# A change to a kernel

A Trainium2 kernel in raw Bass. Each change is traced through the code before it is run; then its result is given, and at the end why.

## The inputs

From the reference program:

~~~python
kernel_name = 'mk_gnn_ffn_d1_gnn_r16_15f1ed'
~~~

The reference program's inputs, by name, type and shape:

~~~text
x: float32 [3125, 256]
src: int32 [50000]
dst: int32 [50000]
L0_gnn_W: float32 [256, 2048]
L0_gnn_att_src: float32 [8, 256]
L0_gnn_att_dst: float32 [8, 256]
L0_gnn_bias: float32 [256]
L0_ffn_router_w: float32 [8, 256]
L0_ffn_w1: float32 [8, 256, 256]
L0_ffn_b1: float32 [8, 256]
L0_ffn_w2: float32 [8, 256, 256]
L0_ffn_b2: float32 [8, 256]
~~~

## The kernel

This version passes the check below. Parts that the changes do not touch are left out, as marked.

~~~python
from contextlib import ExitStack
import concourse.bass as bass
from concourse import mybir
F32 = mybir.dt.float32
I32 = mybir.dt.int32
U32 = mybir.dt.uint32
U8 = mybir.dt.uint8
ALU = mybir.AluOpType
ACT = mybir.ActivationFunctionType
AX_X = mybir.AxisListType.X
P = 128
BIG = 1e30
LN_EPS = 1e-5
SOFTMAX_EPS = 1e-16
NEG_SLOPE = 0.2
RSQRT_MAGIC = float(0x5F3759DF)
NEWTON_STEPS = 3
STAGE2_LINKS = 6
INV_SQRT_LINKS = 4 + 3 * NEWTON_STEPS
CHUNKS = 16
HOME = 32
UNIT = 4
SPREAD = 24
OVER = SPREAD - UNIT
SLOTS = HOME + OVER
HOMES = P // HOME
G_RING = 16
HALF = 8
A_RING = 8
GROUP = 4
ACC_RING = 4
UNROLL = 5
def gat_moe_kernel(nc, x, src, dst, W, att_src, att_dst, gnn_bias, router_w, w1, b1, w2, b2, out):
    N, D = x.shape
    E = src.shape[0]
    H, C = att_src.shape
    NX = router_w.shape[0]
    TILES = -(-N // P)
    FULL = N // P
    LAST = N - FULL * P
    EC = E // CHUNKS
    BLK = P - 3
    KB = EC // BLK
    NB = E // BLK
    NS = TILES * HOMES
# ... lines 46 to 48 left out
    BANK = 512 // (UNIT * H)
    MAX_PLACE = (ACC_RING - 1) * 2 * BANK + HOME // UNIT - 1
    assert MAX_PLACE < 128 and UNIT == 4 and BANK == 16
    ROW = D + H
    node_table = nc.dram_tensor("node_table", [TILES * P, ROW], F32).ap()
    edge_rows = nc.dram_tensor("edge_rows", [CHUNKS, KB, P, D], F32).ap()
    agg_table = nc.dram_tensor("agg_table", [TILES, P, 2 * H * P], F32).ap()
    with ExitStack() as ctx:
        def sb(name, shape, dt=F32):
            return ctx.enter_context(nc.sbuf_tensor(name, shape, dt))
        def sem(name):
            return ctx.enter_context(nc.semaphore(name))
        x_all = sb("x_all", [P, TILES, D])
        W_sb = sb("W_sb", [P, 2, H * C])
        expert_w = sb("expert_w", [P, 2, NX * 2 * D])
# ... lines 64 to 66 left out
        lo_hotT = [expert_w[:, 0, (1 + j) * HALF * P:(1 + j) * HALF * P + HALF * BLK] for j in range(2)]
        hi_picked = expert_w[0:BLK, 1, 0:HALF * TILES * H].rearrange("p (c n) -> p c n", c=HALF)
        hi_hot = expert_w[0:BLK, 1, 2048:2048 + HALF * TILES].rearrange("p (c n) -> p c n", c=HALF)
        reach_junk = expert_w[:, 1, 2560:2560 + NB]
        first_home_bc = expert_w[:, 1, 3072:3072 + NB]
        last_home_bc = expert_w[:, 1, 3584:3584 + NB]
        alpha = sb("alpha", [BLK, NB, H])
        dst_f = sb("dst_f", [BLK, NB])
        dst_rel = sb("dst_rel", [BLK, NB])
# ... lines 76 to 80 left out
        node_ids = sb("node_ids", [P, TILES * P])
        ident = sb("ident", [P, P])
        first_i = sb("first_i", [1, NB], I32)
        last_i = sb("last_i", [1, NB], I32)
# ... lines 85 to 87 left out
        home_f = sb("home_f", [1, NB])
# ... lines 89 to 95 left out
        ones_row = sb("ones_row", [1, P])
# ... lines 97 to 100 left out
        va = sb("va", [P, 2, 2 * H])
# ... lines 102 to 107 left out
        SC = EC + 2
        work = sb("work", [P, 5 * SC])
        edges_i = work[0:2 * CHUNKS, 0:EC].bitcast(I32)
        edges_f = work[0:2 * CHUNKS, SC:SC + EC]
        att_bc = work[:, 2 * SC:2 * SC + 2 * H * C].rearrange("p (a n) -> p a n", a=2)
        att_junk = work[:, 2 * SC + 2 * H * C:2 * SC + 2 * H * C + C]
        ids_i = work[:, 4 * SC:4 * SC + TILES * P // 2].bitcast(I32)
        o = 2 * SC + 2 * H * C + C
        row_tmp = work[0:1, o:o + NB].bitcast(I32)
        first_f = work[0:1, o + NB:o + 2 * NB]
        last_home_f = work[0:1, o + 2 * NB:o + 3 * NB]
        extra_sum = work[0:1, o + 3 * NB:o + 4 * NB + 1]
        assert o + 4 * NB + 1 <= 4 * SC
        extra_f = chain_rows[0:1, 0:NB]
        buf_E = work[:, 0:EC]
        buf_keep = work[:, SC:SC + EC + 1]
        buf_reset = work[:, 2 * SC:2 * SC + EC + 1]
        buf_F = work[:, 3 * SC:3 * SC + EC]
        buf_B = work[:, 4 * SC:4 * SC + EC]
        dst_scan_f = work[:, 3 * SC:3 * SC + EC + 2]
        dst_scan_i = work[:, 4 * SC:4 * SC + EC + 2].bitcast(I32)
        got_rows = [work[:, 3 * SC + j * HALF * ROW:3 * SC + (j + 1) * HALF * ROW].rearrange("p (s d) -> p s d", s=HALF)
                    for j in range(2)]
        o = 0
# ... lines 132 to 147 left out
        stats = sb("stats", [P, TILES, 6])
        mean = sb("mean", [P, TILES])
        rstd = sb("rstd", [P, TILES])
        half = sb("half", [P, TILES])
        inv_tmp = sb("inv_tmp", [P, TILES])
        ring1 = sb("ring1", [P, 2 * UNROLL * D])
        xn = [ring1[:, j * D:(j + 1) * D] for j in range(UNROLL)]
        xnT = [ring1[:, (UNROLL + j) * D:(UNROLL + j + 1) * D] for j in range(UNROLL)]
        carry = ring1[:, 0:4 * HOME * H].rearrange("p (s k d h) -> p s k d h", s=2, k=2, h=H)
        o1 = 4 * HOME * H
        hot = ring1[0:BLK, o1:o1 + A_RING * SPREAD].rearrange("p (s d) -> p s d", s=A_RING)
# ... lines 159 to 168 left out
        cols = sb("cols", [P, 8])
# ... lines 170 to 176 left out
        banks = ctx.enter_context(nc.psum_tensor("banks", [P, 8, 512], F32))
        bank = [banks[:, j, :] for j in range(8)]
# ... lines 179 to 182 left out
        in_x, in_edges, in_att, in_W, in_weights, in_small, in_scan = (
            sem("in_x"), sem("in_edges"), sem("in_att"), sem("in_W"), sem("in_weights"), sem("in_small"), sem("in_scan"))
        in_ends = sem("in_ends")
        dve_chain, pool_chain, act_chain = sem("dve_chain"), sem("pool_chain"), sem("act_chain")
        dve_mark, pool_mark = sem("dve_mark"), sem("pool_mark")
        consts_ready = sem("consts_ready")
        scan_read = sem("scan_read")
        x_pad = sem("x_pad")
        edges_ready = sem("edges_ready")
        edgesT_done, idx_ready = sem("edgesT_done"), sem("idx_ready")
        va_ready = sem("va_ready")
        xn_ready, xnT_done, xnT_ready, score_done, score_copied = (
            sem("xn_ready"), sem("xnT_done"), sem("xnT_ready"), sem("score_done"), sem("score_copied"))
        xn_stored = [sem(f"xn_stored{j}") for j in range(UNROLL)]
        tables_stored = sem("tables_stored")
        scan_pad = sem("scan_pad")
        idx_staged = sem("idx_staged")
# ... lines 200 to 202 left out
        lo_ready, loT_done, loT_ready = sem("lo_ready"), sem("loT_done"), sem("loT_ready")
# ... lines 204 to 208 left out
        home_row_ready, home_bc_done, step_cols_ready, step_row_done = (
            sem("home_row_ready"), sem("home_bc_done"), sem("step_cols_ready"), sem("step_row_done"))
# ... lines 211 to 226 left out
        scan_dst = dst.rearrange("(c j) -> c j", c=CHUNKS)
        block = ctx.enter_context(nc.Block())
        @block.sync
        def _(sp):
            sp.dma_start(edges_i[0:CHUNKS, :], src.rearrange("(c j) -> c j", c=CHUNKS)).then_inc(in_edges, 16)
            sp.dma_start(edges_i[CHUNKS:, :], scan_dst).then_inc(in_edges, 16)
            sp.wait_ge(x_pad, 1)
            sp.dma_start(x_all[:, 0:FULL, :], x[0:FULL * P, :].rearrange("(t p) d -> p t d", p=P)).then_inc(in_x, 16)
            sp.dma_start(x_all[0:LAST, FULL, :], x[FULL * P:N, :]).then_inc(in_x, 16)
            sp.dma_start(W_sb[:, :, :], W.rearrange("(k p) n -> p k n", p=P)).then_inc(in_W, 16)
            for a, att in enumerate((att_src, att_dst)):
                sp.dma_start(att_bc[:, a, :], att.rearrange("h c -> (h c)").partition_broadcast(P)).then_inc(in_att, 16)
            for row, at in ((first_i, 0), (last_i, BLK - 1)):
                sp.dma_start(row[:, :], dst.rearrange("(a b j) -> a b j", a=1, j=BLK)[:, :, at],
                             allow_slow_non_contiguous=True).then_inc(in_ends, 16)
            sp.dma_start(bias_bc[:, :], gnn_bias.partition_broadcast(P)).then_inc(in_small, 16)
            sp.dma_start(b2_sb[:, :], b2).then_inc(in_small, 16)
            for k in range(2):
                sp.dma_start(router_sb[:, k, :], router_w[:, k * P:(k + 1) * P].rearrange("e p -> p e"),
                             allow_slow_non_contiguous=True).then_inc(in_small, 16)
                sp.dma_start(b1_sb[:, :, k], b1[:, k * P:(k + 1) * P].rearrange("e p -> p e"),
                             allow_slow_non_contiguous=True).then_inc(in_small, 16)
            sp.wait_ge(scan_pad, 2)
            for h in range(H):
                r = h * CHUNKS
                sp.dma_start(dst_scan_i[r:r + CHUNKS, 1:EC + 1], scan_dst).then_inc(in_scan, 16)
                sp.dma_start(dst_scan_i[r + 1:r + CHUNKS, 0:1], scan_dst[0:CHUNKS - 1, EC - 1:EC],
                             allow_slow_non_contiguous=True).then_inc(in_scan, 16)
                sp.dma_start(dst_scan_i[r:r + CHUNKS - 1, EC + 1:EC + 2], scan_dst[1:CHUNKS, 0:1],
                             allow_slow_non_contiguous=True).then_inc(in_scan, 16)
            with sp.Fori(0, TILES // UNROLL) as i:
                for j in range(UNROLL):
                    sp.wait_ge(xn_ready, i * UNROLL + (j + 1))
                    sp.dma_start(node_table[:, 0:D].rearrange("(t p) d -> t p d", p=P)[bass.ds(i * UNROLL + j, 1), :, :]
                                 .rearrange("t p d -> (t p) d"), xn[j][:, :]).then_inc(xn_stored[j], 16)
            sp.wait_ge(score_copied, TILES)
            sp.dma_start(node_table[:, D:].rearrange("(t p) h -> p t h", p=P), score_all[:, :, 0:H]).then_inc(tables_stored, 16)
            with sp.Fori(0, KB) as k:
                for j in range(2):
# ... lines 266 to 283 left out
            def load_agg(j, n):
                sp.wait_ge(stage_out[j], (n + 1) * 16)
                sp.dma_start(aggt[j].rearrange("p m n -> p (m n)"),
                             agg_table[bass.ds(n * 2 + j, 1), :, :].rearrange("t p n -> (t p) n")).then_inc(agg_in[j], 16)
            def store_out(j, n):
                sp.wait_ge(y_free, (n * 2 + (j + 1)) * NX + 3)
                sp.dma_start(out[bass.ds((n * 2 + j) * P, P), :], res[j][:, :]).then_inc(out_stored[j], 16)
# ... lines 291 to 308 left out
        def _(pool):
            count = [0]
            def link(ins):
                count[0] += 1
                ins.then_inc(pool_chain, 1)
                pool.wait_ge(pool_chain, count[0])
            pool.memset(x_all[:, FULL, :], 0.0).then_inc(x_pad, 1)
            link(pool.memset(ident[:, :], 0.0))
            pool.affine_select(out=ident[:, :], in_=ident[:, :], compare_op=ALU.not_equal, fill=1.0, base=0,
                               pattern=[[-1, P]], channel_multiplier=1).then_inc(consts_ready, 1)
            link(pool.iota(expert_ids_i[:, :], pattern=[[1, NX]], base=0, channel_multiplier=0))
            pool.tensor_copy(expert_ids[:, :], expert_ids_i[:, :]).then_inc(consts_ready, 1)
            link(pool.iota(home_ids_i[:, :], pattern=[[0, 1]], base=0, channel_multiplier=1))
            pool.tensor_copy(home_ids[:, :], home_ids_i[:, :]).then_inc(consts_ready, 1)
            HALF_IDS = TILES * P // 2
            for n in range(2):
                link(pool.iota(ids_i[:, 0:HALF_IDS], pattern=[[1, HALF_IDS]], base=n * HALF_IDS, channel_multiplier=0))
                link(pool.tensor_copy(node_ids[:, n * HALF_IDS:(n + 1) * HALF_IDS], ids_i[:, 0:HALF_IDS]))
            pool.memset(dst_scan_i[:, 0:1], -1).then_inc(scan_pad, 1)
            pool.memset(dst_scan_i[:, EC + 1:EC + 2], -1).then_inc(scan_pad, 1)
            pool.wait_ge(idx_ready, 1)
            pool.wait_ge(tables_stored, 16)
            for j in range(UNROLL):
                pool.wait_ge(xn_stored[j], 16 * (TILES // UNROLL))
            pool.wait_ge(scan_read, 1)
            with pool.Fori(0, KB) as k:
                for j in range(2):
                    pool.wait_ge(rows_stored[j], k * 16)
# ... lines 337 to 350 left out
            def alphas(b, blocks, width):
                return alpha[:, bass.ds(b, blocks), :].unsqueeze(2).to_broadcast([BLK, blocks, width, H])
# ... lines 353 to 372 left out
            with pool.Fori(0, NB // G_RING) as i:
# ... lines 374 to 378 left out
                with pool.Else():
                    for slot in range(G_RING):
# ... lines 381 to 384 left out
                        with pool.If(more > 0):
                            with pool.Fori(0, more) as d:
# ... lines 387 to 398 left out
                                pool.wait_ge(extra_hot_ready, n + 1)
                                pool.wait_ge(acc_free, at + d + 1)
                                pool.wait_ge(acc_free2, at + d + 1)
                                pool.tensor_tensor(
                                    extra[:, bass.ds(n % 2, 1), :].rearrange("p o (d h) -> p o d h", h=H),
# ... lines 404 to 406 left out
        def _(pe):
            pe.wait_ge(consts_ready, 2)
            pe.wait_ge(edges_ready, 1)
            for k in range(KB):
                m = pe.transpose(bank[k // 16][0:BLK, (k % 16) * 32:(k % 16) * 32 + 32],
                                 edges_f[:, k * BLK:(k + 1) * BLK], ident[0:32, 0:32])
            m.then_inc(edgesT_done, 1)
            pe.wait_ge(va_ready, 1)
            with pe.Fori(0, TILES // UNROLL) as i:
                for j in range(UNROLL):
                    pe.wait_ge(xn_ready, i * UNROLL + (j + 1))
                    pe.wait_ge(score_copied, i * UNROLL)
                    pe.transpose(bank[2 + j][:, 0:P], xn[j][:, 0:P], ident[:, :])
                    pe.transpose(bank[2 + j][:, P:D], xn[j][:, P:D], ident[:, :]).then_inc(xnT_done, 1)
                for j in range(UNROLL):
                    pe.wait_ge(xnT_ready, i * UNROLL + (j + 1))
                    for k in range(2):
                        m = pe.matmul(bank[2 + j][:, D:D + 2 * H], xnT[j][:, k * P:(k + 1) * P], va[:, k, :],
                                      start=(k == 0), stop=(k == 1))
                    m.then_inc(score_done, 1)
            pe.wait_ge(home_row_ready, 1)
            for to, row in ((0, first_f), (1, home_f), (7, last_home_f)):
                m = pe.matmul(bank[to][:, 0:NB], ones_row[0:1, :], row[0:1, :], start=True, stop=True)
            m.then_inc(home_bc_done, 1)
            pe.wait_ge(step_cols_ready, 1)
            pe.transpose(bank[1][0:1, 0:P], step_cols[:, 0:1], ident[:, :]).then_inc(step_row_done, 1)
            pe.wait_ge(steps_ready, 1)
            pe.wait_ge(score_copied, TILES)
            def turn_lo(j, n):
                pe.wait_ge(lo_ready, n + 1)
                pe.wait_ge(loT_ready, n)
                for c in range(HALF):
                    m = pe.transpose(bank[c // 4][:, (c % 4) * P:(c % 4) * P + BLK], lo_hot[:, c, :], ident[0:BLK, 0:BLK])
                m.then_inc(loT_done, 1)
            def pick_lo(j, n):
                pe.wait_ge(loT_ready, n + 1)
                pe.wait_ge(hi_read, n)
                for c in range(HALF):
                    m = pe.matmul(bank[2 + c // 2][0:BLK, (c % 2) * TILES * H:(c % 2 + 1) * TILES * H],
                                  lo_hotT[j][:, c * BLK:(c + 1) * BLK], score_all[:, :, H:2 * H], start=True, stop=True)
                m.then_inc(hi_done, 1)
# ... lines 448 to 474 left out
            def add_block(at, slot):
                for k in range(2):
                    m = pe.matmul(units[:, bass.ds(at + k * BANK, SPREAD // UNIT), :],
                                  rows[0:BLK, slot, k * P:(k + 1) * P],
                                  spread[:, slot % A_RING, :].rearrange("p (q n) -> p q n", n=UNIT * H),
                                  start=False, stop=True, skip_group_check=True)
                    m.then_inc(progress if k else block_done, 1)
# ... lines 482 to 517 left out
            def project(j, n):
                pe.wait_ge(agg_in[j], (n + 1) * 16)
                for k in range(2):
                    for h in range(H):
                        m = pe.matmul(bank[0][:, 0:C], aggt[j][:, k * H + h, :], W_sb[:, k, h * C:(h + 1) * C],
                                      start=(k == 0 and h == 0), stop=(k == 1 and h == H - 1))
                m.then_inc(proj_done, 1)
            def turn_tn(j, t):
                pe.wait_ge(tn_ready, t + 1)
                for k in range(2):
                    m = pe.transpose(bank[1][:, k * P:(k + 1) * P], tn[j][:, k * P:(k + 1) * P], ident[:, :])
                m.then_inc(tr_done, 1)
            def router(j, t):
                pe.wait_ge(tT_ready, t + 1)
                for k in range(2):
                    m = pe.matmul(bank[1][:, D:D + NX], tT[j][:, k, :], router_sb[:, k, :], start=(k == 0), stop=(k == 1))
                m.then_inc(logit_done, 1)
            def turn_comb(j, t):
                pe.wait_ge(comb_ready, t + 1)
                pe.transpose(bank[1][0:NX, 384:384 + P], comb[j][:, :], ident[:, :]).then_inc(combT_done, 1)
            def bias_mix(t):
                pe.wait_ge(combT_ready, t + 1)
                pe.matmul(bank[1][:, 0:D], combT[:, :], b2_sb[:, :], start=True, stop=True).then_inc(b2_done, 1)
            def up(j, e):
                for f in range(2):
                    for k in range(2):
                        m = pe.matmul(h_bank[e % 3][:, f * P:(f + 1) * P], w1_sb[:, e, k, f * P:(f + 1) * P],
                                      tT[j][:, k, :], start=(k == 0), stop=(k == 1))
                m.then_inc(hT_done, 1)
            def down(j, e, t):
                pe.wait_ge(h_ready, t * NX + (e + 1))
                pe.wait_ge(y_free, t * NX + ((2, 3, 1)[e] if e < 3 else e + 1))
                for f in range(2):
                    m = pe.matmul(y_bank[e % 3][:, 0:D], h_sb[e % 3][:, f, :], w2_sb[:, e, f, :],
                                  start=(f == 0), stop=(f == 1))
                m.then_inc(y_done, 1)
# ... lines 554 to 595 left out
            def copy_lo(j, n):
                act.wait_ge(loT_done, n + 1)
                for q in range(2):
                    c = act.copy(lo_hotT[j][:, q * 4 * BLK:(q + 1) * 4 * BLK].rearrange("p (c n) -> p c n", c=4),
                                 bank[q].rearrange("p (c n) -> p c n", c=4)[:, :, 0:BLK])
                c.then_inc(loT_ready, 1)
# ... lines 602 to 617 left out
            def tile_out(j, n):
                for v in range(HOMES):
                    at = (n * 2 + j) * HOMES + v
                    last = act.value_load(steps_to[0:1, bass.ds(at, 1)], min_val=0, max_val=2 * NB + NS)
                    act.wait_ge(progress, last)
                    act.copy(carry[:, v % 2, :, 0:OVER, :], sums[:, v, :, HOME:SLOTS, :]).then_inc(carried, 1)
                    act.wait_ge(summed, at + 1)
                    act.copy(bank[2 * v][:, 0:SLOTS * H], zeros[:, 0:1].to_broadcast([P, SLOTS * H])).then_inc(acc_free, 1)
                act.dma_start(agg_table[bass.ds(n * 2 + j, 1), :, :].rearrange("t p n -> (t p) n"),
                              stage[j].rearrange("p m n -> p (m n)")).then_inc(stage_out[j], 16)
# ... lines 628 to 632 left out
            def turn(j, t):
                act.wait_ge(tr_done, t + 1)
                act.copy(tT[j][:, :, :], bank[1][:, 0:D].rearrange("p (k n) -> p k n", k=2)).then_inc(tT_ready, 1)
            def route(j, t):
                act.wait_ge(shift_ready, t + 1)
                act.activation(small[j][:, 8:8 + NX], bank[1][:, D:D + NX], ACT.Exp, bias=small[j][:, 0:1],
                               accum_out=small[j][:, 1:2]).then_inc(exp_ready, 1)
            def mix(t):
                act.wait_ge(combT_done, t + 1)
                act.copy(combT[:, :], bank[1][0:NX, 384:384 + P]).then_inc(combT_ready, 1)
            def gelus(e, t):
                act.wait_ge(hT_done, t * NX + (e + 1))
                for f in range(2):
                    g = act.activation(h_sb[e % 3][:, f, :], h_bank[e % 3][:, f * P:(f + 1) * P], ACT.Gelu,
                                       bias=b1_sb[:, e, f:f + 1])
                g.then_inc(h_ready, 1)
            def tile(j, n, ahead):
                t = n * 2 + j
                for e in range(NX):
                    gelus(e, t)
                    if ahead and e == 3:
                        turn(1 - j, t + 1)
                    if ahead and e == 4:
                        route(1 - j, t + 1)
                if ahead:
                    mix(t + 1)
# ... lines 659 to 666 left out
        def _(dve):
            count = [0]
            def link(ins):
                count[0] += 1
                ins.then_inc(dve_chain, 1)
                dve.wait_ge(dve_chain, count[0])
            link(dve.memset(zeros[:, :], 0.0))
            def inv_sqrt(chained, y, var, t, half_v):
                chained(dve.tensor_scalar(half_v, var, LN_EPS, None, ALU.add))
                chained(dve.tensor_single_scalar(t.bitcast(I32), half_v.bitcast(I32), 1, op=ALU.arith_shift_right))
                chained(dve.tensor_scalar(y.bitcast(I32), t.bitcast(I32), -1.0, RSQRT_MAGIC, ALU.mult, ALU.add))
                chained(dve.tensor_scalar(half_v, half_v, -0.5, None, ALU.mult))
                for _ in range(NEWTON_STEPS):
                    chained(dve.tensor_tensor(t, y, y, ALU.mult))
                    chained(dve.tensor_tensor(t, t, half_v, ALU.mult))
                    chained(dve.scalar_tensor_tensor(y, t, 1.5, y, ALU.add, ALU.mult))
            link(dve.memset(ones_row[:, :], 1.0))
            link(dve.memset(src_k[:, :, :], 0))
            link(dve.memset(dst_k[:, :, :], 0))
            dve.wait_ge(in_edges, 32)
            dve.tensor_copy(edges_f, edges_i).then_inc(edges_ready, 1)
            dve.wait_ge(in_x, 32)
            with dve.Fori(0, TILES) as t:
                dve.bn_stats(stats[:, bass.ds(t, 1), :].rearrange("p t s -> p (t s)"),
                             x_all[:, bass.ds(t, 1), :].rearrange("p t d -> p (t d)")).then_inc(dve_chain, 1)
            count[0] += TILES
            dve.wait_ge(dve_chain, count[0])
            link(dve.tensor_tensor(mean[:, :], stats[:, :, 1], stats[:, :, 4], ALU.add))
            link(dve.tensor_scalar(mean[:, :], mean[:, :], 0.5, None, ALU.mult))
            link(dve.tensor_tensor(half[:, :], stats[:, :, 1], stats[:, :, 4], ALU.subtract))
            link(dve.tensor_scalar(half[:, :], half[:, :], 0.5, None, ALU.mult))
            link(dve.tensor_tensor(half[:, :], half[:, :], half[:, :], ALU.mult))
            link(dve.tensor_tensor(rstd[:, :], stats[:, :, 2], stats[:, :, 5], ALU.add))
            link(dve.scalar_tensor_tensor(rstd[:, :], rstd[:, :], 1.0 / D, half[:, :], ALU.mult, ALU.add))
            inv_sqrt(link, rstd[:, :], rstd[:, :], half[:, :], inv_tmp[:, :])
            dve.wait_ge(in_att, 32)
            dve.wait_ge(in_W, 16)
            for a in range(2):
                for k in range(2):
                    for h in range(H):
                        link(dve.tensor_tensor_reduce(out=att_junk, in0=W_sb[:, k, h * C:(h + 1) * C],
                                                      in1=att_bc[:, a, h * C:(h + 1) * C], scale=1.0, scalar=0.0,
                                                      op0=ALU.mult, op1=ALU.add,
                                                      accum_out=va[:, k, a * H + h:a * H + h + 1]))
            dve.sem_inc(va_ready, 1)
            with dve.Fori(0, TILES // UNROLL) as i:
                for j in range(UNROLL):
                    dve.wait_ge(xn_stored[j], i * 16)
                    dve.wait_ge(xnT_done, i * UNROLL)
                    dve.tensor_scalar(xn[j][:, :].unsqueeze(1), x_all[:, bass.ds(i * UNROLL + j, 1), :],
                                      mean[:, bass.ds(i * UNROLL + j, 1)], rstd[:, bass.ds(i * UNROLL + j, 1)],
                                      ALU.subtract, ALU.mult).then_inc(xn_ready, 1)
            dve.wait_ge(edgesT_done, 1)
            for n, (k0, k1) in enumerate(((0, 16), (16, KB))):
                v = bank[n][0:BLK, 0:(k1 - k0) * 32].rearrange("p (k c) -> p k c", c=32)
# ... lines 722 to 729 left out
            link(dve.tensor_copy(dst_hi[:, :, :], dst_k[:, :, :]))
            dve.wait_ge(in_ends, 32)
            link(dve.tensor_single_scalar(row_tmp[:, :], first_i[:, :], ACC_RING * HOME - 1, op=ALU.bitwise_and))
            link(dve.tensor_single_scalar(row_tmp[:, :], row_tmp[:, :], 2, op=ALU.arith_shift_right))
# ... lines 734 to 758 left out
            link(dve.tensor_reduce(far_f[:, 1, :], extra_f[:, :].rearrange("p (i b) -> p i b", b=G_RING), AX_X, ALU.max))
            link(dve.tensor_tensor(far_f[:, 0, :], far_f[:, 0, :], far_f[:, 1, :], ALU.add))
            link(dve.tensor_copy(far[:, :], far_f[:, 0, :]))
            dve.wait_ge(consts_ready, 3)
            dve.wait_ge(home_bc_done, 1)
            link(dve.scalar_tensor_tensor(dst_rel[:, :], bank[0][0:BLK, 0:NB], -1.0, dst_f[:, :], ALU.mult, ALU.add))
            link(dve.tensor_scalar(reach_junk[0:BLK, :], dst_rel[:, :], float(SPREAD), None, ALU.is_ge))
# ... lines 766 to 776 left out
            dve.wait_ge(step_row_done, 1)
            dve.tensor_copy(steps_to[:, :], bank[1][0:1, 0:P]).then_inc(steps_ready, 1)
            dve.wait_ge(in_scan, 16 * 3 * H)
            link(dve.tensor_copy(dst_scan_f, dst_scan_i))
            link(dve.tensor_tensor(buf_keep, dst_scan_f[:, 0:EC + 1], dst_scan_f[:, 1:EC + 2], ALU.is_equal))
            dve.sem_inc(scan_read, 1)
            link(dve.tensor_scalar(buf_reset, buf_keep, 1.0, BIG, ALU.subtract, ALU.mult))
            link(dve.tensor_reduce(cols[:, 2:3], buf_keep[:, 0:EC], AX_X, ALU.min))
            link(dve.tensor_reduce(cols[:, 3:4], buf_keep[:, 1:EC + 1], AX_X, ALU.min))
            link(dve.tensor_scalar(cols[:, 4:6], cols[:, 2:4], 1.0, BIG, ALU.subtract, ALU.mult))
            def one_hot_lo(k, j, n):
                dve.wait_ge(loT_done, n)
                dve.tensor_tensor(lo_hot[:, :, :], node_ids[0:BLK, 0:P].unsqueeze(1).to_broadcast([BLK, HALF, P]),
                                  dst_lo[:, bass.ds(k, 1), j * HALF:(j + 1) * HALF].rearrange("p o c -> p (o c)")
                                  .unsqueeze(2).to_broadcast([BLK, HALF, P]), ALU.is_equal).then_inc(lo_ready, 1)
            def pick_hi(k, j, l):
                l(dve.tensor_tensor(hi_hot[:, :, :], node_ids[0:BLK, 0:TILES].unsqueeze(1).to_broadcast([BLK, HALF, TILES]),
                                    dst_hi[:, bass.ds(k, 1), j * HALF:(j + 1) * HALF].rearrange("p o c -> p (o c)")
                                    .unsqueeze(2).to_broadcast([BLK, HALF, TILES]), ALU.is_equal))
                dve.wait_ge(hi_done, k * 2 + (j + 1))
                for q in range(HALF // 2):
                    m = dve.tensor_tensor(
                        hi_picked[:, 2 * q:2 * q + 2, :].rearrange("p c (t h) -> p c t h", h=H),
                        bank[2 + q][0:BLK, 0:2 * TILES * H].rearrange("p (c t h) -> p c t h", c=2, h=H),
                        hi_hot[:, 2 * q:2 * q + 2, :].unsqueeze(3).to_broadcast([BLK, 2, TILES, H]), ALU.mult)
                m.then_inc(hi_read, 1)
                dve.wait_ge(hi_read, k * 2 + (j + 1))
                l(dve.tensor_reduce(score_d[j][:, :, :], hi_picked[:, :, :].rearrange("p c (t h) -> p c h t", h=H),
                                    AX_X, ALU.add))
            def edge_score(k, j, l):
                dve.wait_ge(got[j], k * (16 * HALF) + 16 * HALF)
                dve.tensor_tensor(edge_z[:, :, :], got_rows[j][0:BLK, :, D:ROW], score_d[j][:, :, :], ALU.add)\
                    .then_inc(got_used[j], 1)
                dve.wait_ge(got_used[j], k + 1)
                if j == 0:
                    dve.wait_ge(edgeT_done, k)
                l(dve.scalar_tensor_tensor(
                    edge_e[:, :].rearrange("p (h c) -> p c h", h=H)[:, j * HALF:(j + 1) * HALF, :], edge_z[:, :, :],
                    NEG_SLOPE, edge_z[:, :, :], ALU.mult, ALU.max))
# ... lines 816 to 819 left out
            with dve.Fori(0, KB) as k:
                at = [0]
                def link_k(ins):
                    at[0] += 1
                    ins.then_inc(dve_chain, 1)
                    dve.wait_ge(dve_chain, k * STAGE2_LINKS + (base + at[0]))
                one_hot_lo(k + 1, 0, k * 2 + 2)
                pick_hi(k, 1, link_k)
                edge_score(k, 0, link_k)
                one_hot_lo(k + 1, 1, k * 2 + 3)
                pick_hi(k + 1, 0, link_k)
                edge_score(k, 1, link_k)
                dve.sem_inc(edge_ready, 1)
                assert at[0] == STAGE2_LINKS
            count[0] += KB * STAGE2_LINKS
            dve.wait_ge(edge_copied, KB)
            for j in range(2):
                dve.wait_ge(rows_stored[j], 16 * KB)
            turn = [0]
            def chained_scan(res_v, data0, data1, all_keep, op0, op1, init, back):
# ... lines 840 to 844 left out
                link(dve.tensor_copy(cols[:, 1:2], all_keep))
                dve.tensor_copy(cols[:, 0:1], end).then_inc(col_ready, 1)
                dve.wait_ge(row_done, n + 1)
                link(dve.tensor_copy(chain_rows[0:1, 0:2 * P], bank[0][0:1, 0:2 * P]))
# ... lines 849 to 880 left out
            def tile_sums(j, n):
                dve.wait_ge(stage_out[j], n * 16)
                for v in range(HOMES):
                    dve.wait_ge(carried, (n * 2 + j) * HOMES + (v + 1))
                    dve.tensor_tensor(stage[j].rearrange("p (k h) n -> p k n h", k=2)[:, :, v * HOME:(v + 1) * HOME, :],
                                      sums[:, v, :, 0:HOME, :], carry[:, (v + 1) % 2, :, :, :], ALU.add).then_inc(summed, 1)
                    dve.wait_ge(summed, (n * 2 + j) * HOMES + (v + 1))
                    dve.memset(bank[2 * v + 1][:, 0:SLOTS * H], 0.0).then_inc(acc_free2, 1)
# ... lines 889 to 898 left out
            def linker(t, at):
                k = [at]
                def link_t(ins, nop_after=False):
                    k[0] += 1
                    ins.then_inc(dve_chain, 1)
                    dve.wait_ge(dve_chain, t * per_tile + (start + k[0]))
                    if nop_after:
                        dve.sem_inc(dve_mark, 1)
                link_t.count = k
                return link_t
            def normalise(j, t):
                l = linker(t, 0)
                s = small[j]
                dve.wait_ge(proj_done, t + 1)
                l(dve.scalar_tensor_tensor(y1[j][:, :].unsqueeze(1), bank[0][:, 0:D].unsqueeze(1), 1.0 / H,
                                           x_all[:, bass.ds(t, 1), :], ALU.mult, ALU.add))
                l(dve.bn_stats(s[:, 40:46], y1[j][:, :]), True)
                l(dve.bn_aggr(s[:, 46:48], s[:, 40:46]))
                inv_sqrt(l, s[:, 48:49], s[:, 47:48], s[:, 66:67], s[:, 67:68])
                dve.tensor_scalar(tn[j][:, :], y1[j][:, :], s[:, 46:47], s[:, 48:49], ALU.subtract, ALU.mult)\
                    .then_inc(tn_ready, 1)
                assert l.count[0] == head_links
# ... lines 921 to 940 left out
            def begin(j, t, n):
                l = linker(t, head_links + route_links)
                dve.wait_ge(out_stored[j], n * 16)
                l(dve.tensor_tensor(res[j][:, :], y1[j][:, :], tn[j][:, :], ALU.add))
                dve.wait_ge(b2_done, t + 1)
                l(dve.tensor_tensor(res[j][:, :], res[j][:, :], bank[1][:, 0:D], ALU.add))
            def mix(j, t, e):
                dve.wait_ge(y_done, t * NX + (e + 1))
                dve.scalar_tensor_tensor(res[j][:, :], y_bank[e % 3][:, 0:D], comb[j][:, e:e + 1], res[j][:, :],
                                         ALU.mult, ALU.add).then_inc(y_free, 1)
                if e < NX - 1:
                    dve.wait_ge(y_free, t * NX + (e + 4))
            def tile(j, n, ahead):
                t = n * 2 + j
                if ahead:
                    normalise(1 - j, t + 1)
                for e in range(NX):
                    mix(j, t, e)
                    if ahead and e == 2:
                        route(1 - j, t + 1)
                if ahead:
                    begin(1 - j, t + 1, n + j)
# ... lines 963 to 969 left out
_INS = ['x', 'src', 'dst', 'L0_gnn_W', 'L0_gnn_att_src', 'L0_gnn_att_dst', 'L0_gnn_bias', 'L0_ffn_router_w',
        'L0_ffn_w1', 'L0_ffn_b1', 'L0_ffn_w2', 'L0_ffn_b2']
def kernel(**inputs):
# ... lines 973 to 978 left out
    for name in _INS:
        a = _np.ascontiguousarray(inputs[name])
        arrays[f"in_{name}"] = a
        args.append(nc.dram_tensor(f"in_{name}", a.shape, _mybir.dt.from_np(a.dtype), kind="ExternalInput").ap())
    args.append(nc.dram_tensor("out_0", inputs['x'].shape, _mybir.dt.float32, kind="ExternalOutput").ap())
# ... lines 984 to 987 left out
~~~

## The check

Each version is built for the chip and then run in the instruction-level simulator with its race detector on. The run must end, and the outputs must be finite and agree with the reference within bounds. A version can fail by a data race, a semaphore race, a deadlock, NaN or inf, wrong values, a read of memory that it has not written, or a refusal by the build. The simulator fills memory that was never written with NaN and refuses most reads of bytes that still belong to an earlier tile.

## Change 1, to the kernel above

~~~diff
--- before.py
+++ after.py
@@ -15,7 +15,7 @@
 NEG_SLOPE = 0.2
 RSQRT_MAGIC = float(0x5F3759DF)
 NEWTON_STEPS = 3
-STAGE2_LINKS = 6
+STAGE2_LINKS = 8
 INV_SQRT_LINKS = 4 + 3 * NEWTON_STEPS
 CHUNKS = 16
 HOME = 32
@@ -67,9 +67,9 @@
         lo_hotT = [expert_w[:, 0, (1 + j) * HALF * P:(1 + j) * HALF * P + HALF * BLK] for j in range(2)]
         hi_picked = expert_w[0:BLK, 1, 0:HALF * TILES * H].rearrange("p (c n) -> p c n", c=HALF)
         hi_hot = expert_w[0:BLK, 1, 2048:2048 + HALF * TILES].rearrange("p (c n) -> p c n", c=HALF)
-        reach_junk = expert_w[:, 1, 2560:2560 + NB]
-        first_home_bc = expert_w[:, 1, 3072:3072 + NB]
-        last_home_bc = expert_w[:, 1, 3584:3584 + NB]
+        stage1 = expert_w[:, :, :].rearrange("p a n -> p (a n)")
+        xn = stage1[:, 0:TILES * D].rearrange("p (t d) -> p t d", d=D)
+        reach_junk, first_home_bc, last_home_bc = (stage1[:, TILES * D + n * NB:TILES * D + (n + 1) * NB] for n in range(3))
         alpha = sb("alpha", [BLK, NB, H])
         dst_f = sb("dst_f", [BLK, NB])
         dst_rel = sb("dst_rel", [BLK, NB])
@@ -109,23 +109,25 @@
         work = sb("work", [P, 5 * SC])
         edges_i = work[0:2 * CHUNKS, 0:EC].bitcast(I32)
         edges_f = work[0:2 * CHUNKS, SC:SC + EC]
-        att_bc = work[:, 2 * SC:2 * SC + 2 * H * C].rearrange("p (a n) -> p a n", a=2)
-        att_junk = work[:, 2 * SC + 2 * H * C:2 * SC + 2 * H * C + C]
-        ids_i = work[:, 4 * SC:4 * SC + TILES * P // 2].bitcast(I32)
-        o = 2 * SC + 2 * H * C + C
-        row_tmp = work[0:1, o:o + NB].bitcast(I32)
-        first_f = work[0:1, o + NB:o + 2 * NB]
-        last_home_f = work[0:1, o + 2 * NB:o + 3 * NB]
-        extra_sum = work[0:1, o + 3 * NB:o + 4 * NB + 1]
-        assert o + 4 * NB + 1 <= 4 * SC
+        o = 3 * SC
+        att_bc = work[:, o:o + 2 * H * C].rearrange("p (a n) -> p a n", a=2)
+        o += 2 * H * C
+        att_junk = work[:, o:o + C]
+        o += C
+        ids_i = work[:, o:o + TILES * P // 2].bitcast(I32)
+        assert o + TILES * P // 2 <= 5 * SC
+        o = TILES * D
+        row_tmp = stage1[0:1, o:o + NB].bitcast(I32)
+        first_f = stage1[0:1, o + NB:o + 2 * NB]
+        last_home_f = stage1[0:1, o + 2 * NB:o + 3 * NB]
+        extra_sum = stage1[0:1, o + 3 * NB:o + 4 * NB + 1]
         extra_f = chain_rows[0:1, 0:NB]
         buf_E = work[:, 0:EC]
         buf_keep = work[:, SC:SC + EC + 1]
         buf_reset = work[:, 2 * SC:2 * SC + EC + 1]
         buf_F = work[:, 3 * SC:3 * SC + EC]
         buf_B = work[:, 4 * SC:4 * SC + EC]
-        dst_scan_f = work[:, 3 * SC:3 * SC + EC + 2]
-        dst_scan_i = work[:, 4 * SC:4 * SC + EC + 2].bitcast(I32)
+        dst_scan = work[:, 2 * SC:2 * SC + EC + 2].bitcast(I32)
         got_rows = [work[:, 3 * SC + j * HALF * ROW:3 * SC + (j + 1) * HALF * ROW].rearrange("p (s d) -> p s d", s=HALF)
                     for j in range(2)]
         o = 0
@@ -151,8 +153,7 @@
         half = sb("half", [P, TILES])
         inv_tmp = sb("inv_tmp", [P, TILES])
         ring1 = sb("ring1", [P, 2 * UNROLL * D])
-        xn = [ring1[:, j * D:(j + 1) * D] for j in range(UNROLL)]
-        xnT = [ring1[:, (UNROLL + j) * D:(UNROLL + j + 1) * D] for j in range(UNROLL)]
+        xnT = [ring1[:, j * D:(j + 1) * D] for j in range(UNROLL)]
         carry = ring1[:, 0:4 * HOME * H].rearrange("p (s k d h) -> p s k d h", s=2, k=2, h=H)
         o1 = 4 * HOME * H
         hot = ring1[0:BLK, o1:o1 + A_RING * SPREAD].rearrange("p (s d) -> p s d", s=A_RING)
@@ -186,14 +187,13 @@
         dve_chain, pool_chain, act_chain = sem("dve_chain"), sem("pool_chain"), sem("act_chain")
         dve_mark, pool_mark = sem("dve_mark"), sem("pool_mark")
         consts_ready = sem("consts_ready")
-        scan_read = sem("scan_read")
         x_pad = sem("x_pad")
         edges_ready = sem("edges_ready")
         edgesT_done, idx_ready = sem("edgesT_done"), sem("idx_ready")
         va_ready = sem("va_ready")
         xn_ready, xnT_done, xnT_ready, score_done, score_copied = (
             sem("xn_ready"), sem("xnT_done"), sem("xnT_ready"), sem("score_done"), sem("score_copied"))
-        xn_stored = [sem(f"xn_stored{j}") for j in range(UNROLL)]
+        xn_stored = sem("xn_stored")
         tables_stored = sem("tables_stored")
         scan_pad = sem("scan_pad")
         idx_staged = sem("idx_staged")
@@ -230,15 +230,15 @@
         def _(sp):
             sp.dma_start(edges_i[0:CHUNKS, :], src.rearrange("(c j) -> c j", c=CHUNKS)).then_inc(in_edges, 16)
             sp.dma_start(edges_i[CHUNKS:, :], scan_dst).then_inc(in_edges, 16)
+            for row, at in ((first_i, 0), (last_i, BLK - 1)):
+                sp.dma_start(row[:, :], dst.rearrange("(a b j) -> a b j", a=1, j=BLK)[:, :, at],
+                             allow_slow_non_contiguous=True).then_inc(in_ends, 16)
             sp.wait_ge(x_pad, 1)
             sp.dma_start(x_all[:, 0:FULL, :], x[0:FULL * P, :].rearrange("(t p) d -> p t d", p=P)).then_inc(in_x, 16)
             sp.dma_start(x_all[0:LAST, FULL, :], x[FULL * P:N, :]).then_inc(in_x, 16)
             sp.dma_start(W_sb[:, :, :], W.rearrange("(k p) n -> p k n", p=P)).then_inc(in_W, 16)
             for a, att in enumerate((att_src, att_dst)):
                 sp.dma_start(att_bc[:, a, :], att.rearrange("h c -> (h c)").partition_broadcast(P)).then_inc(in_att, 16)
-            for row, at in ((first_i, 0), (last_i, BLK - 1)):
-                sp.dma_start(row[:, :], dst.rearrange("(a b j) -> a b j", a=1, j=BLK)[:, :, at],
-                             allow_slow_non_contiguous=True).then_inc(in_ends, 16)
             sp.dma_start(bias_bc[:, :], gnn_bias.partition_broadcast(P)).then_inc(in_small, 16)
             sp.dma_start(b2_sb[:, :], b2).then_inc(in_small, 16)
             for k in range(2):
@@ -249,16 +249,15 @@
             sp.wait_ge(scan_pad, 2)
             for h in range(H):
                 r = h * CHUNKS
-                sp.dma_start(dst_scan_i[r:r + CHUNKS, 1:EC + 1], scan_dst).then_inc(in_scan, 16)
-                sp.dma_start(dst_scan_i[r + 1:r + CHUNKS, 0:1], scan_dst[0:CHUNKS - 1, EC - 1:EC],
+                sp.dma_start(dst_scan[r:r + CHUNKS, 1:EC + 1], scan_dst).then_inc(in_scan, 16)
+                sp.dma_start(dst_scan[r + 1:r + CHUNKS, 0:1], scan_dst[0:CHUNKS - 1, EC - 1:EC],
                              allow_slow_non_contiguous=True).then_inc(in_scan, 16)
-                sp.dma_start(dst_scan_i[r:r + CHUNKS - 1, EC + 1:EC + 2], scan_dst[1:CHUNKS, 0:1],
+                sp.dma_start(dst_scan[r:r + CHUNKS - 1, EC + 1:EC + 2], scan_dst[1:CHUNKS, 0:1],
                              allow_slow_non_contiguous=True).then_inc(in_scan, 16)
             with sp.Fori(0, TILES // UNROLL) as i:
-                for j in range(UNROLL):
-                    sp.wait_ge(xn_ready, i * UNROLL + (j + 1))
-                    sp.dma_start(node_table[:, 0:D].rearrange("(t p) d -> t p d", p=P)[bass.ds(i * UNROLL + j, 1), :, :]
-                                 .rearrange("t p d -> (t p) d"), xn[j][:, :]).then_inc(xn_stored[j], 16)
+                sp.wait_ge(xn_ready, i * UNROLL + UNROLL)
+                sp.dma_start(node_table[:, 0:D].rearrange("(t p) d -> p t d", p=P)[:, bass.ds(i * UNROLL, UNROLL), :],
+                             xn[:, bass.ds(i * UNROLL, UNROLL), :]).then_inc(xn_stored, 16)
             sp.wait_ge(score_copied, TILES)
             sp.dma_start(node_table[:, D:].rearrange("(t p) h -> p t h", p=P), score_all[:, :, 0:H]).then_inc(tables_stored, 16)
             with sp.Fori(0, KB) as k:
@@ -313,6 +312,8 @@
                 ins.then_inc(pool_chain, 1)
                 pool.wait_ge(pool_chain, count[0])
             pool.memset(x_all[:, FULL, :], 0.0).then_inc(x_pad, 1)
+            pool.memset(dst_scan[:, 0:1], -1).then_inc(scan_pad, 1)
+            pool.memset(dst_scan[:, EC + 1:EC + 2], -1).then_inc(scan_pad, 1)
             link(pool.memset(ident[:, :], 0.0))
             pool.affine_select(out=ident[:, :], in_=ident[:, :], compare_op=ALU.not_equal, fill=1.0, base=0,
                                pattern=[[-1, P]], channel_multiplier=1).then_inc(consts_ready, 1)
@@ -324,13 +325,11 @@
             for n in range(2):
                 link(pool.iota(ids_i[:, 0:HALF_IDS], pattern=[[1, HALF_IDS]], base=n * HALF_IDS, channel_multiplier=0))
                 link(pool.tensor_copy(node_ids[:, n * HALF_IDS:(n + 1) * HALF_IDS], ids_i[:, 0:HALF_IDS]))
-            pool.memset(dst_scan_i[:, 0:1], -1).then_inc(scan_pad, 1)
-            pool.memset(dst_scan_i[:, EC + 1:EC + 2], -1).then_inc(scan_pad, 1)
+            pool.sem_inc(consts_ready, 1)
             pool.wait_ge(idx_ready, 1)
             pool.wait_ge(tables_stored, 16)
-            for j in range(UNROLL):
-                pool.wait_ge(xn_stored[j], 16 * (TILES // UNROLL))
-            pool.wait_ge(scan_read, 1)
+            pool.wait_ge(xn_stored, 16 * (TILES // UNROLL))
+            pool.wait_ge(va_ready, 1)
             with pool.Fori(0, KB) as k:
                 for j in range(2):
                     pool.wait_ge(rows_stored[j], k * 16)
@@ -411,23 +410,26 @@
                 m = pe.transpose(bank[k // 16][0:BLK, (k % 16) * 32:(k % 16) * 32 + 32],
                                  edges_f[:, k * BLK:(k + 1) * BLK], ident[0:32, 0:32])
             m.then_inc(edgesT_done, 1)
-            pe.wait_ge(va_ready, 1)
-            with pe.Fori(0, TILES // UNROLL) as i:
+            pe.wait_ge(home_row_ready, 1)
+            for to, row in ((0, first_f), (1, home_f), (7, last_home_f)):
+                m = pe.matmul(bank[to][:, 0:NB], ones_row[0:1, :], row[0:1, :], start=True, stop=True)
+            m.then_inc(home_bc_done, 1)
+            for i in range(TILES // UNROLL):
                 for j in range(UNROLL):
-                    pe.wait_ge(xn_ready, i * UNROLL + (j + 1))
-                    pe.wait_ge(score_copied, i * UNROLL)
-                    pe.transpose(bank[2 + j][:, 0:P], xn[j][:, 0:P], ident[:, :])
-                    pe.transpose(bank[2 + j][:, P:D], xn[j][:, P:D], ident[:, :]).then_inc(xnT_done, 1)
+                    n = i * UNROLL + j
+                    pe.wait_ge(xn_ready, n + 1)
+                    if i:
+                        pe.wait_ge(score_copied, n + 1 - UNROLL)
+                    pe.transpose(bank[2 + j][:, 0:P], xn[:, n, 0:P], ident[:, :])
+                    pe.transpose(bank[2 + j][:, P:D], xn[:, n, P:D], ident[:, :]).then_inc(xnT_done, 1)
+                if i == 0:
+                    pe.wait_ge(va_ready, 1)
                 for j in range(UNROLL):
                     pe.wait_ge(xnT_ready, i * UNROLL + (j + 1))
                     for k in range(2):
                         m = pe.matmul(bank[2 + j][:, D:D + 2 * H], xnT[j][:, k * P:(k + 1) * P], va[:, k, :],
                                       start=(k == 0), stop=(k == 1))
                     m.then_inc(score_done, 1)
-            pe.wait_ge(home_row_ready, 1)
-            for to, row in ((0, first_f), (1, home_f), (7, last_home_f)):
-                m = pe.matmul(bank[to][:, 0:NB], ones_row[0:1, :], row[0:1, :], start=True, stop=True)
-            m.then_inc(home_bc_done, 1)
             pe.wait_ge(step_cols_ready, 1)
             pe.transpose(bank[1][0:1, 0:P], step_cols[:, 0:1], ident[:, :]).then_inc(step_row_done, 1)
             pe.wait_ge(steps_ready, 1)
@@ -685,37 +687,6 @@
             link(dve.memset(dst_k[:, :, :], 0))
             dve.wait_ge(in_edges, 32)
             dve.tensor_copy(edges_f, edges_i).then_inc(edges_ready, 1)
-            dve.wait_ge(in_x, 32)
-            with dve.Fori(0, TILES) as t:
-                dve.bn_stats(stats[:, bass.ds(t, 1), :].rearrange("p t s -> p (t s)"),
-                             x_all[:, bass.ds(t, 1), :].rearrange("p t d -> p (t d)")).then_inc(dve_chain, 1)
-            count[0] += TILES
-            dve.wait_ge(dve_chain, count[0])
-            link(dve.tensor_tensor(mean[:, :], stats[:, :, 1], stats[:, :, 4], ALU.add))
-            link(dve.tensor_scalar(mean[:, :], mean[:, :], 0.5, None, ALU.mult))
-            link(dve.tensor_tensor(half[:, :], stats[:, :, 1], stats[:, :, 4], ALU.subtract))
-            link(dve.tensor_scalar(half[:, :], half[:, :], 0.5, None, ALU.mult))
-            link(dve.tensor_tensor(half[:, :], half[:, :], half[:, :], ALU.mult))
-            link(dve.tensor_tensor(rstd[:, :], stats[:, :, 2], stats[:, :, 5], ALU.add))
-            link(dve.scalar_tensor_tensor(rstd[:, :], rstd[:, :], 1.0 / D, half[:, :], ALU.mult, ALU.add))
-            inv_sqrt(link, rstd[:, :], rstd[:, :], half[:, :], inv_tmp[:, :])
-            dve.wait_ge(in_att, 32)
-            dve.wait_ge(in_W, 16)
-            for a in range(2):
-                for k in range(2):
-                    for h in range(H):
-                        link(dve.tensor_tensor_reduce(out=att_junk, in0=W_sb[:, k, h * C:(h + 1) * C],
-                                                      in1=att_bc[:, a, h * C:(h + 1) * C], scale=1.0, scalar=0.0,
-                                                      op0=ALU.mult, op1=ALU.add,
-                                                      accum_out=va[:, k, a * H + h:a * H + h + 1]))
-            dve.sem_inc(va_ready, 1)
-            with dve.Fori(0, TILES // UNROLL) as i:
-                for j in range(UNROLL):
-                    dve.wait_ge(xn_stored[j], i * 16)
-                    dve.wait_ge(xnT_done, i * UNROLL)
-                    dve.tensor_scalar(xn[j][:, :].unsqueeze(1), x_all[:, bass.ds(i * UNROLL + j, 1), :],
-                                      mean[:, bass.ds(i * UNROLL + j, 1)], rstd[:, bass.ds(i * UNROLL + j, 1)],
-                                      ALU.subtract, ALU.mult).then_inc(xn_ready, 1)
             dve.wait_ge(edgesT_done, 1)
             for n, (k0, k1) in enumerate(((0, 16), (16, KB))):
                 v = bank[n][0:BLK, 0:(k1 - k0) * 32].rearrange("p (k c) -> p k c", c=32)
@@ -759,6 +730,36 @@
             link(dve.tensor_reduce(far_f[:, 1, :], extra_f[:, :].rearrange("p (i b) -> p i b", b=G_RING), AX_X, ALU.max))
             link(dve.tensor_tensor(far_f[:, 0, :], far_f[:, 0, :], far_f[:, 1, :], ALU.add))
             link(dve.tensor_copy(far[:, :], far_f[:, 0, :]))
+            dve.wait_ge(in_x, 32)
+            with dve.Fori(0, TILES // UNROLL) as i:
+                for j in range(UNROLL):
+                    dve.bn_stats(stats[:, bass.ds(i * UNROLL + j, 1), :].rearrange("p t s -> p (t s)"),
+                                 x_all[:, bass.ds(i * UNROLL + j, 1), :].rearrange("p t d -> p (t d)")).then_inc(dve_chain, 1)
+            count[0] += TILES
+            dve.wait_ge(dve_chain, count[0])
+            link(dve.tensor_tensor(mean[:, :], stats[:, :, 1], stats[:, :, 4], ALU.add))
+            link(dve.tensor_scalar(mean[:, :], mean[:, :], 0.5, None, ALU.mult))
+            link(dve.tensor_tensor(half[:, :], stats[:, :, 1], stats[:, :, 4], ALU.subtract))
+            link(dve.tensor_scalar(half[:, :], half[:, :], 0.5, None, ALU.mult))
+            link(dve.tensor_tensor(half[:, :], half[:, :], half[:, :], ALU.mult))
+            link(dve.tensor_tensor(rstd[:, :], stats[:, :, 2], stats[:, :, 5], ALU.add))
+            link(dve.scalar_tensor_tensor(rstd[:, :], rstd[:, :], 1.0 / D, half[:, :], ALU.mult, ALU.add))
+            inv_sqrt(link, rstd[:, :], rstd[:, :], half[:, :], inv_tmp[:, :])
+            dve.wait_ge(in_att, 32)
+            dve.wait_ge(in_W, 16)
+            for a in range(2):
+                for k in range(2):
+                    for h in range(H):
+                        link(dve.tensor_tensor_reduce(out=att_junk, in0=W_sb[:, k, h * C:(h + 1) * C],
+                                                      in1=att_bc[:, a, h * C:(h + 1) * C], scale=1.0, scalar=0.0,
+                                                      op0=ALU.mult, op1=ALU.add,
+                                                      accum_out=va[:, k, a * H + h:a * H + h + 1]))
+            dve.sem_inc(va_ready, 1)
+            with dve.Fori(0, TILES // UNROLL) as i:
+                for j in range(UNROLL):
+                    t = i * UNROLL + j
+                    dve.tensor_scalar(xn[:, bass.ds(t, 1), :], x_all[:, bass.ds(t, 1), :], mean[:, bass.ds(t, 1)],
+                                      rstd[:, bass.ds(t, 1)], ALU.subtract, ALU.mult).then_inc(xn_ready, 1)
             dve.wait_ge(consts_ready, 3)
             dve.wait_ge(home_bc_done, 1)
             link(dve.scalar_tensor_tensor(dst_rel[:, :], bank[0][0:BLK, 0:NB], -1.0, dst_f[:, :], ALU.mult, ALU.add))
@@ -777,13 +778,11 @@
             dve.wait_ge(step_row_done, 1)
             dve.tensor_copy(steps_to[:, :], bank[1][0:1, 0:P]).then_inc(steps_ready, 1)
             dve.wait_ge(in_scan, 16 * 3 * H)
-            link(dve.tensor_copy(dst_scan_f, dst_scan_i))
-            link(dve.tensor_tensor(buf_keep, dst_scan_f[:, 0:EC + 1], dst_scan_f[:, 1:EC + 2], ALU.is_equal))
-            dve.sem_inc(scan_read, 1)
-            link(dve.tensor_scalar(buf_reset, buf_keep, 1.0, BIG, ALU.subtract, ALU.mult))
-            link(dve.tensor_reduce(cols[:, 2:3], buf_keep[:, 0:EC], AX_X, ALU.min))
-            link(dve.tensor_reduce(cols[:, 3:4], buf_keep[:, 1:EC + 1], AX_X, ALU.min))
+            link(dve.tensor_tensor(cols[:, 2:4], dst_scan[:, 0:2], dst_scan[:, EC:EC + 2], ALU.is_equal))
             link(dve.tensor_scalar(cols[:, 4:6], cols[:, 2:4], 1.0, BIG, ALU.subtract, ALU.mult))
+            dve.wait_ge(xn_stored, 16 * (TILES // UNROLL))
+            dve.wait_ge(xnT_done, TILES)
+            dve.wait_ge(consts_ready, 4)
             def one_hot_lo(k, j, n):
                 dve.wait_ge(loT_done, n)
                 dve.tensor_tensor(lo_hot[:, :, :], node_ids[0:BLK, 0:P].unsqueeze(1).to_broadcast([BLK, HALF, P]),
@@ -829,9 +828,15 @@
                 one_hot_lo(k + 1, 1, k * 2 + 3)
                 pick_hi(k + 1, 0, link_k)
                 edge_score(k, 1, link_k)
+                at_k = bass.ds(k * BLK, BLK)
+                link_k(dve.tensor_tensor(buf_keep[:, at_k], dst_scan[:, at_k], dst_scan[:, bass.ds(k * BLK + 1, BLK)],
+                                         ALU.is_equal))
+                link_k(dve.tensor_scalar(buf_reset[:, at_k], buf_keep[:, at_k], 1.0, BIG, ALU.subtract, ALU.mult))
                 dve.sem_inc(edge_ready, 1)
                 assert at[0] == STAGE2_LINKS
             count[0] += KB * STAGE2_LINKS
+            link(dve.tensor_tensor(buf_keep[:, EC:EC + 1], dst_scan[:, EC:EC + 1], dst_scan[:, EC + 1:EC + 2], ALU.is_equal))
+            link(dve.tensor_scalar(buf_reset[:, EC:EC + 1], buf_keep[:, EC:EC + 1], 1.0, BIG, ALU.subtract, ALU.mult))
             dve.wait_ge(edge_copied, KB)
             for j in range(2):
                 dve.wait_ge(rows_stored[j], 16 * KB)
~~~

### Trace

1. The hunks in order.
 - `STAGE2_LINKS` goes from 6 to 8.
 - `xn`, `reach_junk`, `first_home_bc` and `last_home_bc` become views of `stage1`, which is flat `expert_w`.
 - In `work`, `att_bc`, `att_junk` and `ids_i` move to 3*SC and up. The row scratch moves to `stage1` partition 0. One `dst_scan` at 2*SC replaces `dst_scan_f` and `dst_scan_i`.
 - `xnT` moves to the start of `ring1`.
 - `scan_read` goes, and `xn_stored` becomes one semaphore.
 - SP: the `in_ends` loads come earlier, and `xn` is stored five tiles per DMA.
 - Pool: the pads come first, a fourth `consts_ready` increment is added, and the gather waits change.
 - PE: the home matmuls precede an unrolled xn loop, and `va_ready` is waited for later.
 - DVE: statistics, `va` and `xn` move after the index work. Keep and reset are built per block inside the stage 2 loop.

2. Shapes. `BANK == 16` gives 512/(4H) = 16, so H = 8. The input shapes give C = D = 256. The old assert `o + 4 * NB + 1 <= 4 * SC` with SC = 125*KB + 2 and NB = 16*KB needs KB >= 24. The old `3584 + NB` end needs NX >= 8, so `stage1` has at least 8192 columns. TILES is not printed as a number. It is a multiple of 5 and, with four homes per tile in one 128-wide step row, at most 30. Take TILES = 20 and KB = 25 as an illustration: SC = 3127, NB = 400.

3. Do the new views fit? `ids_i` ends at 3*SC + 4096 + 256 + 1280 = 3*SC + 5632, and 2*SC = 6254, so the assert holds. In `stage1` the scratch ends at 5120 + 1601 = 6721, below 8192. TILES = 25 gives 5952 and 8001, which also fit. `expert_w` and `work` keep their sizes.

4. Row scratch against broadcasts. `first_f` lies on partition 0 of `first_home_bc`, and `last_home_f` on that of `last_home_bc`. Can DVE overwrite them while PE still reads? PE reads them in the home matmuls, whose last one increments `home_bc_done`. DVE runs `dve.wait_ge(home_bc_done, 1)` before `dst_rel` and the broadcast work. `row_tmp` shares bytes with `reach_junk`, but only linked DVE instructions use both. No overwrite is possible in the printed lines. The text between is partly left out.

5. `xn` lifetime. DVE writes tiles 0..19 to columns 0..5119 with no reuse, so the removed `xn_stored[j]` and `xnT_done` waits protect nothing. SP waits 5, 10, 15, 20 on `xn_ready` and stores tiles 0-4, 5-9, 10-14, 15-19. The one semaphore is waited for only at 16*4 = 64, the full total. The Trainium skill's DMA page says intermediate values of a shared semaphore prove nothing, and none is used here.

6. Later, `lo_hot`, `lo_hotT` and `hi_picked` (columns 4096..5375) overwrite `xn`. DVE waits `xn_stored` 64 and `xnT_done` TILES before defining and running stage 2. `lo_hotT` is written by ACT only after `loT_done`, which follows `lo_ready`. `hi_hot` (6144..6303) overlays `last_home_bc`, a DVE-only buffer. The readers of `xn` are both covered.

7. PE loop. Trip 0 transposes into banks 2..6, waits `va_ready`, then scores. Trip 1, j = 0 waits `score_copied` 1, and j = 4 waits 5. Trip 3, j = 4 (n = 19) waits 15. Each is the count for that very bank's previous score if copies run in tile order; the copying lines are left out. `xnT[j]` is read by matmuls that precede the next transposes in PE program order, and the skill says matmuls complete in that order, so `xnT_done` covers that reuse.

8. Home matmuls now come early, in banks 0, 1 and 7. Transposes and scores use banks 2..6. Banks 0 and 1 held the edge transposes, and DVE's reads of them precede the home rows. The step transpose into bank 1 waits `step_cols_ready`. No bank is shared at once.

9. Deadlock? DVE needs `edgesT_done`; PE needs `edges_ready` and `consts_ready` 2, both early. DVE raises `home_row_ready` in left-out lines around the row work. It then produces `va` and `xn`, and only later waits `home_bc_done`. PE raises `home_bc_done` right after `home_row_ready`, before it waits for `xn_ready` or `va_ready`. SP's wait on `scan_pad` depends only on early Pool memsets. No cycle appears; the ACT order is partly left out.

10. `work` conflicts. `got_rows` covers 3*SC..3*SC+4223, over `att_bc` and part of `att_junk`. Pool waits `va_ready`, raised after every linked reduce. `ids_i` starts at 3*SC + 4352, above that. `dst_scan` fills 2*SC..3*SC-1 exactly and touches neither `edges_f` nor `att_bc`. Removing `scan_read` is covered because the scan data no longer lies under the gathers.

11. Pads. Both memsets of -1 precede all scan DMAs through `scan_pad` 2. The three DMAs per head write columns 1..EC, 0 and EC+1, which are disjoint. 8 heads * 16 rows fill 128 partitions, so no byte of `dst_scan` is unwritten. `in_scan` is waited for at its full 16*3*8.

12. `node_ids`. The old order came through the late `scan_pad`. Is it lost? The new `pool.sem_inc(consts_ready, 1)` follows the `link` wait on the last copy, and DVE waits 4 before `one_hot_lo`. Can that increment meet a wait for 3? The first three come from earlier Pool instructions on the strict FIFO queue the skill describes. The fourth is issued after a later Pool instruction has completed, so 3 keeps its meaning.

13. In-place keep and reset. Does `buf_reset` destroy needed ids, both being at 2*SC? Trip 0 reads ids 0..125, then writes resets 0..124. Trip 1 reads 125..250, intact. Trip 12 reads 1500..1625 and writes 1500..1624. Trip 24 reads 3000..3125 and writes 3000..3124. The tail reads EC = 3125 and EC+1, and writes 3125. `link_k` completes each comparison before the overwrite. `buf_keep` lies over `edges_f`, whose PE reads ended at `edgesT_done`.

14. Link count: `pick_hi` gives 2 twice and `edge_score` 1 twice, so 6, plus 2 = 8. The loop adds KB*8 to `count`, and the tail links follow. The chain values agree.

15. `cols[:, 2:4]` now compares ids 0 with EC and 1 with EC+1. The former minimum over keeps is the same fact only for sorted `dst`. The kernel takes each block's first and last id as its range (`first_i`, `last_i`), so it already relies on that. A -1 pad never equals a node id. The comparison takes int32 inputs and gives fp32; ids are below 2^24, so the skill's fp32 conversion is exact. Operands are SBUF on DVE, all from partition 0.

16. Weighing: no printed line gives a fault. The riskiest new access is the in-place `buf_reset` over `dst_scan`, closed by the `link_k` around the `buf_keep` comparison and by the one-id lookahead. The left-out ACT order and scratch users keep some doubt. The forecast is a pass.

Verdict before the run: it passes the check (chance of passing: 80 in 100).

### Result

The version passed the check.

## Why change 1 passed

A near version failed with a data race:

~~~text
RaceCondition: Single-core race (core 0)
READ(node_ids) without proper synchronization with prior op WRITE(node_ids) which is Pool instruction #16, but this READ is only synchronized with Pool instructions through #14.
Prior Instruction I-301 :  PL TensorCopy wait:S[pool_chain]>=4 out=[dt.float32@node_ids_set:[[3200, 128], [1, 1600]]] in=[dt.int32@work_set+13733:[[15635, 128], [1, 1600]]]  update:S[pool_chain]++1
Current Instruction I-6224 : DVE TensorTensor wait:S[loT_done]>=0 out=[dt.float32@expert_w_set:[[8192, 125], [1, 1024]]] in=[dt.float32@node_ids_set:[[3200, 125], [0, 8], [1, 128]], dt.float32@dst_lo_set:[[416, 125], [1, 8], [0, 128]]] op=AluOpType.is_equal  update:S[lo_ready]++1
~~~

From that version to this one:

~~~diff
--- before.py
+++ after.py
@@ -326,4 +326,5 @@
                 link(pool.iota(ids_i[:, 0:HALF_IDS], pattern=[[1, HALF_IDS]], base=n * HALF_IDS, channel_multiplier=0))
                 link(pool.tensor_copy(node_ids[:, n * HALF_IDS:(n + 1) * HALF_IDS], ids_i[:, 0:HALF_IDS]))
+            pool.sem_inc(consts_ready, 1)
             pool.wait_ge(idx_ready, 1)
             pool.wait_ge(tables_stored, 16)
@@ -782,4 +783,5 @@
             dve.wait_ge(xn_stored, 16 * (TILES // UNROLL))
             dve.wait_ge(xnT_done, TILES)
+            dve.wait_ge(consts_ready, 4)
             def one_hot_lo(k, j, n):
                 dve.wait_ge(loT_done, n)
~~~

The rule comes from the message: a read needs an ordering path from the write of the same bytes. DVE's first `one_hot_lo` reads `node_ids`, which Pool fills with two `tensor_copy` instructions. Before the change the order ran through the late pads: linked copies, then the `scan_pad` memsets, SP's `pool.memset`-gated scan loads, then `dve.wait_ge(in_scan, 16 * 3 * H)`. Moving the pads ahead of the copies cuts that path.

The near version lacks exactly `pool.sem_inc(consts_ready, 1)` and `dve.wait_ge(consts_ready, 4)`. Its message names I-301, a copy waiting for `pool_chain` 4. The fourth link is the first `ids_i` iota, so this is the first of the two copies. I-6224 is the `lo_hot` comparison, ordered only through Pool #14, while the write is #16; its `loT_done` wait is for 0. The earlier `consts_ready` 3 likely gives that #14.

In this version the increment follows `link`'s wait on the second copy, link 7, so value 4 covers both halves. The other close place, `buf_reset` over `dst_scan`, is held by `link_k` on the comparison: trip k writes ids 125k to 125k+124, and trip k+1 reads from 125(k+1).

On a chip. No chip run of this version is shown, and a pass in the simulator leaves that open.

The trace in hindsight. The forecast was right, and step 12 decided it. The message gives `node_ids` 3200 wide, so TILES is 25, not the illustrative 20.

Step 5: "DVE writes tiles 0..19 to columns 0..5119" and "16*4 = 64"; the facts are tiles 0..24, columns 0..6399 and 80. Its list "SP waits 5, 10, 15, 20" lacks a fifth wait, for 25, which stores tiles 20-24.

Step 6: "`xn_stored` 64" is 80, and "(columns 4096..5375)" is 4096..5695 for `hi_picked`. "`hi_hot` (6144..6303) overlays `last_home_bc`, a DVE-only buffer" is false: it spans 6144..6343, inside `xn`, which SP and PE read; `last_home_bc` is 7200..7599. The `xn_stored` and `xnT_done` waits cover it.

Steps 4, 7 and 9 lean on left-out lines, and step 15 on an inference about sorted `dst`. The pass settles these for the simulator's check and input.

To carry over. When a change moves memsets whose semaphore also ordered earlier writes on that engine, trace every later reader of those writes, such as a table filled by Pool and read by DVE, and find the wait that now orders it.
